# A change to a kernel

A Trainium2 kernel in raw Bass. Each change is traced through the code before it is run; then its result is given, and at the end why.

## The inputs

From the reference program:

~~~python
kernel_name = 'mk_gnn_preln_d1_gnn_r32_d9c630'
~~~

The reference program's inputs, by name, type and shape:

~~~text
x: float32 [500, 256]
src: int32 [16500]
dst: int32 [16500]
edge_attr_128: float32 [16500, 128]
edge_weight: float32 [16500]
L0_gnn_w1: float32 [256, 64]
L0_gnn_b1: float32 [64]
L0_gnn_kw1: float32 [128, 32]
L0_gnn_kb1: float32 [32]
L0_gnn_kw2: float32 [32, 4160]
L0_gnn_kb2: float32 [4160]
L0_gnn_w2: float32 [64, 256]
L0_gnn_b2: float32 [256]
L0_gnn_g_in: float32 [256]
L0_gnn_be_in: float32 [256]
L0_gnn_m_in: float32 [256]
L0_gnn_v_in: float32 [256]
L0_gnn_g_msg: float32 [64]
L0_gnn_be_msg: float32 [64]
L0_gnn_m_msg: float32 [64]
L0_gnn_v_msg: float32 [64]
L0_gnn_g_upd: float32 [64]
L0_gnn_be_upd: float32 [64]
L0_gnn_m_upd: float32 [64]
L0_gnn_v_upd: float32 [64]
L0_gnn_g_out: float32 [256]
L0_gnn_be_out: float32 [256]
L0_gnn_m_out: float32 [256]
L0_gnn_v_out: float32 [256]
~~~

## The kernel

This version passes the check below. Parts that the changes do not touch are left out, as marked.

~~~python
import concourse.bass as bass
from concourse import mybir
from contextlib import ExitStack
N, D, E, H, KH, DE = 500, 256, 16500, 64, 32, 128
P = 128
TILES = -(-E // P)
QT = 4
HT = QT // 2
GQ = 4
GT = QT * GQ
GROUPS = TILES // GT
assert TILES == GROUPS * GT + 1
FQUADS = GROUPS * GQ
QUADS = FQUADS + 1
PAIRS = 2 * FQUADS + 1
HALVES = 4
WIN = 2 * HALVES
C1 = KH + 1
RW = HALVES * C1
TW = RW + WIN
ODD_B, MAIN, EVEN_B = 0, 2, C1 + 2
CA = EVEN_B + 2
AW = N // 2 + HALVES - 1
NC, NP = 4, N // 4
SETTLED = 5
UPD_PART = 3
UPDATES = 6
SWEEPS = -(-N // WIN)
LEAD = 3
SPEC = 2
BEFORE = LEAD + 1
EDGE_STEPS = BEFORE + GROUPS - LEAD
SLOTS = LEAD + 1
FULL_NP = 112
AM_SPLIT = CA // 2
K_EVEN, K_ODD, K_BLOCKS = C1, C1 + 1, C1 + 2
K_PARTS = (0, 9, 18, 27, K_BLOCKS)
UPD_STEPS = 1 + (C1 + 1) // 2
WARM_FRONT = 28
K_LOADS = 16 * (len(K_PARTS) - 1)
YQ_BEFORE = LEAD * GQ + 1
SRC_PARTS = (GQ, GQ, 2 * GQ, 2 * GQ, 2 * GQ)
SRC_BEHIND = (LEAD, LEAD + 2, LEAD + 3)
assert sum(SRC_PARTS) == FQUADS
BN_EPS = LN_EPS = 1e-5
MID = (WIN - 1) / 2
SETS = 6
IN, MSG, UPD, OUT = slice(0, 2), 2, 3, slice(4, 6)
COLS = 5 * SETS + 1
PARAMS = 2 * H + KH + COLS + TILES + P + NC + H
def gnn_kernel(nc, x, src_row, src_first, src_dst, params, ea_t, kmat, w2t, out):
    fp32, bf16, i16, i32, u32 = (mybir.dt.float32, mybir.dt.bfloat16, mybir.dt.int16, mybir.dt.int32,
                                 mybir.dt.uint32)
    ALU = mybir.AluOpType
    ACT = mybir.ActivationFunctionType
    AX = mybir.AxisListType
    ds = bass.ds
    table = nc.dram_tensor("m_table", (2 * N, P), fp32).ap()
    with ExitStack() as ctx:
        def sb(name, shape, dt=fp32):
            return ctx.enter_context(nc.sbuf_tensor(name, shape, dt))
        def pb(name, shape, dt=fp32):
            return ctx.enter_context(nc.psum_tensor(name, shape, dt))
        def sem(name):
            return ctx.enter_context(nc.semaphore(name))
# ... lines 66 to 78 left out
            (last - P - NC - TILES, last - P - NC),
            (last - P - NC, last - NC),
            (last - NC, last),
            (last, PARAMS)))
        kb1c = colp[:, COLS - 1:COLS]
        kbd = sb("kbd", [P, K_BLOCKS, H])
        w2t_s = sb("w2t_s", [P, 2, P])
        var = sb("var", [P, SETS])
        sd = sb("sd", [P, SETS])
        rs = sb("rs", [P, SETS])
        nt = sb("nt", [P, SETS])
        scl = sb("scl", [P, SETS])
        bia = sb("bia", [P, SETS])
        w2e = sb("w2e", [P, D])
        shift = sb("shift", [P, D])
        diag = sb("diag", [P, 2, 2, P])
        ones_wide = sb("ones_wide", [P, P])
        yr = sb("yr", [P, 2, QT * P])
        zero = sb("zero", [P, 1])
        st = sb("st", [NP, NC, 6])
        mv = sb("mv", [NP, NC, 2])
        lv = sb("lv", [NP, NC])
        lsd = sb("lsd", [NP, NC])
        lrs = sb("lrs", [NP, NC])
        lnt = sb("lnt", [NP, NC])
        lnb = sb("lnb", [NP, NC])
        h = sb("h", [NP, NC, D])
        lit = sb("lit", [P, 2, N])
        mt = sb("mt", [P, N // 2])
        m3 = sb("m3", [NP, NC, 3, H], bf16)
        mrem = sb("mrem", [NP, NC, H])
        mrem2 = sb("mrem2", [NP, NC, H])
        mtab = sb("mtab", [NP, NC, 2, P])
        nid = sb("nid", [P, NC, HT * P], i16)
        odd = sb("odd", [P, 2, TILES], i32)
        par_i, tpar_i = odd[:, 0, :], odd[:, 1, :]
        par = sb("par", [P, TILES, 2])
        gidx = sb("gidx", [P, TILES], i32)
        base = sb("base", [P, TILES])
        half_f = sb("half_f", [1, TILES - 1 + GT])
        half_i = sb("half_i", [1, TILES - 1 + GT], i32)
        rel = sb("rel", [P, TILES])
        base_i = sb("base_i", [P, TILES], i32)
        rel_i = sb("rel_i", [P, TILES], i32)
        off = rel
        worst = sb("worst", [P, 1])
        bad = sb("bad", [P, 1])
        back_in = sb("back_in", [P, TILES - SETTLED * GT])
        late = sb("late", [P, 1])
        ones = sb("ones", [P, 1])
        root_of_one = sb("root_of_one", [P, 1])
        flag = sb("flag", [1, 1], i32)
        wsel = sb("wsel", [P, TILES, 2, HALVES])
        wa = sb("wa", [P, TILES, HALVES])
        rsb = sb("rsb", [P, TILES, KH])
        rq = sb("rq", [P, GQ, QT, H])
        ohx = sb("ohx", [NP, SPEC, NC, HT * P], bf16)
        oh = sb("oh", [NP, GQ, NC, HT * P], bf16)
        sg = sb("sg", [P, GQ, HT, P])
        sm = sb("sm", [P, 2, HT, 2, H])
        rhs = sb("rhs", [P, 2, QT, C1, HALVES])
        am = sb("am", [P, CA, AW])
        idle = sb("idle", [P, 512], bf16)
        updt = lit[:, 0, 0:N // 2]
        usum = lit[:, 1, :].rearrange("p (c b n) -> p c b n", c=2, b=2)
        outs = h[:].rearrange("p (c b) d -> p c b d", b=2)
        pf = pb("pf", [P, 2, 512])
        pr = pb("pr", [P, 2, 512])
        pa = pb("pa", [P, 4, 512])
        ld = {k: sem("ld_" + k) for k in ("x", "first", "src0", "src1", "src2", "src3", "src4", "ends", "k", "w2", "prm",
                                          "ea_last")}
        ea_pre = [sem(f"ea_pre{i}") for i in range(2 * LEAD)]
        ea_in = [sem(f"ea_in{i}") for i in range(GROUPS - LEAD)]
        gathered = [sem(f"gathered{i}") for i in range(GQ)]
        dv = sem("dv")
        win_step = sem("win_step")
        cleared = sem("cleared")
        ones_ready = sem("ones_ready")
        idle_ready = sem("idle_ready")
        stats_ready = sem("stats_ready")
        roots_ready = sem("roots_ready")
        scales_ready = sem("scales_ready")
        h_ready = sem("h_ready")
        h_last_ready = sem("h_last_ready")
        hT_ready = sem("hT_ready")
        li_ready = sem("li_ready")
        z_ready = sem("z_ready")
        mt_ready = sem("mt_ready")
        mT_ready = sem("mT_ready")
        m3_ready = sem("m3_ready")
        mT_again = sem("mT_again")
        mtab_ready = sem("mtab_ready")
        table_sent = sem("table_sent")
        ids_ready = sem("ids_ready")
        bad_ready = sem("bad_ready")
        nid_ready = sem("nid_ready")
        flag_ready = sem("flag_ready")
        odd_ready = sem("odd_ready")
        index_step = sem("index_step")
        places_ready = sem("places_ready")
        gather_may_start = sem("gather_may_start")
        y_made = sem("y_made")
        y_rectified = sem("y_rectified")
        y_turned = sem("y_turned")
        edge_taken = sem("edge_taken")
        r_ready = sem("r_ready")
        onehot_ready = sem("onehot_ready")
        extra_ready = sem("extra_ready")
        front_done = sem("front_done")
        sm_ready = sem("sm_ready")
        rhs_ready = sem("rhs_ready")
        back_done = sem("back_done")
        added = sem("added")
        sweep_done = sem("sweep_done")
        first_half_made = sem("first_half_made")
        u_done = sem("u_done")
        halves_copied = sem("halves_copied")
        halves_summed = sem("halves_summed")
        updt_ready = sem("updt_ready")
        diag_ready = sem("diag_ready")
        shift_ready = sem("shift_ready")
        xb_ready = sem("xb_ready")
        w2e_ready = sem("w2e_ready")
        out_mm = sem("out_mm")
        out_ready = sem("out_ready")
        out_sent = sem("out_sent")
        block = ctx.enter_context(nc.Block())
        def y_bank(number):
            return pa[:, 2, :] if number == 1 else pr[:, 0, :]
        def out_bank(rows):
            return pf[0:NP, 1 - rows, rows * D:(rows + 1) * D] if rows < 2 else pa[0:NP, rows, 0:D]
        def load_flag(eng):
            eng.wait_ge(flag_ready, 1)
            return eng.value_load(flag[0:1, 0:1], min_val=0, max_val=P)
# ... lines 213 to 232 left out
        def _(sp):
# ... lines 234 to 236 left out
            def load_src(part):
                cols = slice(sum(SRC_PARTS[:part]) * HT * P, sum(SRC_PARTS[:part + 1]) * HT * P)
                sp.dma_start(srcb[:, cols], src_row[:, cols].to_broadcast([P, SRC_PARTS[part] * HT * P])
                             ).then_inc(ld[f"src{part}"], 16)
# ... lines 241 to 252 left out
            for g in range(LEAD + 1, GROUPS):
                sp.wait_ge(y_made, YQ_BEFORE + (g - LEAD) * GQ)
                sp.dma_start(ea[:, g % SLOTS, :], ea_t[:, g * GT * P:(g + 1) * GT * P]).then_inc(ea_in[g - LEAD], 16)
                blocks = slice(K_PARTS[g - SLOTS], K_PARTS[g - SLOTS + 1])
                sp.dma_start(kbd[:, blocks, :], kmat[:, blocks, :]).then_inc(ld["k"], 16)
                if g in SRC_BEHIND:
                    load_src(2 + SRC_BEHIND.index(g))
# ... lines 260 to 264 left out
        def _(pool):
            nc.gpsimd.memset(am[:, 0:AM_SPLIT, :], 0.0).then_inc(cleared, 1)
            def step(ins):
                done[0] += 1
                ins.then_inc(index_step, 1)
                pool.wait_ge(index_step, done[0])
            done = [0]
            pool.wait_ge(ld["ends"], 16)
            pool.wait_ge(odd_ready, 1)
            step(nc.gpsimd.tensor_tensor(base_i[:], tile_i, tpar_i, ALU.subtract))
            step(nc.gpsimd.tensor_tensor(rel_i[:], dste, base_i[:], ALU.subtract))
            nc.gpsimd.tensor_copy(rel[:], rel_i[:]).then_inc(places_ready, 1)
            step(nc.gpsimd.tensor_copy(base[:], base_i[:]))
            step(nc.gpsimd.tensor_copy(par[:, :, 1], par_i))
            nc.gpsimd.tensor_scalar(par[:, :, 0], par[:, :, 1], -1.0, 1.0, ALU.mult, ALU.add)
            step(nc.gpsimd.tensor_scalar(gidx[:], srce, 2.0, None, ALU.mult))
            step(nc.gpsimd.tensor_tensor(gidx[:], gidx[:], par_i, ALU.add))
            nc.gpsimd.tensor_scalar(half_f[:, 0:SETTLED * GT], base[0:1, 0:SETTLED * GT], 0.5, None, ALU.mult)
            step(nc.gpsimd.tensor_scalar(half_f[:, SETTLED * GT:TILES], base[0:1, SETTLED * GT:], 0.5, float(NP),
                                         ALU.mult, ALU.max))
            nc.gpsimd.tensor_copy(half_i[:], half_f[:]).then_inc(ids_ready, 1)
# ... lines 286 to 308 left out
        def _(act):
# ... lines 310 to 313 left out
            nc.scalar.copy(am[:, AM_SPLIT:, :], zero[:].unsqueeze(2).to_broadcast([P, CA - AM_SPLIT, AW])
                           ).then_inc(cleared, 1)
            def rectify(number, quads, buf, bank, parts=P, width=QT * P):
                act.wait_ge(y_made, quads)
                nc.scalar.activation(buf[0:parts, 0:width], bank[0:parts, 0:width], ACT.Relu,
                                     bias=kb1c[0:parts]).then_inc(y_rectified, 1)
            def store_r(t0, number, tiles=GT):
                act.wait_ge(y_turned, number + 1)
                if tiles == GT:
                    nc.scalar.copy(rsb[:, ds(t0, GT), :].rearrange("p (j i) c -> p i j c", i=QT),
                                   pr[:, 1, :].rearrange("p (i j c) -> p i j c", i=QT, j=GQ)).then_inc(edge_taken, 1)
                else:
                    nc.scalar.copy(rsb[:, t0, :], pr[:, 1, 0:KH]).then_inc(edge_taken, 1)
# ... lines 327 to 331 left out
            def node_numbers(pair):
                at = slice(2 * pair, 2 * pair + 2)
                nc.scalar.copy(nid[:, at, :], pcols[:, at].unsqueeze(2).to_broadcast([P, 2, HT * P])).then_inc(nid_ready, 1)
# ... lines 335 to 345 left out
            act.wait_ge(z_ready, 1)
            nc.scalar.activation(mt[:], pa[:, 0, 0:N // 2], ACT.Relu, scale=scl[:, MSG:MSG + 1],
                                 bias=bia[:, MSG:MSG + 1]).then_inc(mt_ready, 1)
            rectify(0, GQ, yr[:, 0], y_bank(0))
            act.wait_ge(mT_again, 1)
            mp = pa[0:NP, 3, 0:NC * H].rearrange("p (c k) -> p c k", k=H)
            for b in range(2):
                ins = nc.scalar.copy(mtab[:, :, b, b * H:(b + 1) * H], mp)
# ... lines 354 to 359 left out
            def sweep(s):
                f0, p0, t0 = s * FQUADS, s * PAIRS, s * TILES
                first_sweep = isinstance(s, int)
                def take_r(tile, qi, slot, tiles=QT, first=False):
                    if not first:
                        act.wait_ge(back_done, p0 + 2 * (qi - 3))
                    nc.scalar.copy(rq[:, slot, 0:tiles, 0:KH], rsb[:, ds(tile, tiles), :]).then_inc(r_ready, 1)
                def place_messages(qi, tile, pq, first=False):
                    act.wait_ge(front_done, f0 + (qi + 1))
# ... lines 369 to 397 left out
                            store_r((LEAD - 1) * GT, LEAD - 1)
                        if early and q == 1:
                            store_r(TILES - 1, LEAD, 1)
                        if edge and q == 2:
                            act.wait_ge(y_turned, g - 1 + BEFORE)
                            rectify(g - 1 + BEFORE, g * GQ + YQ_BEFORE, yr[:, 1], y_bank(0))
                        if edge and q == GQ - 1:
                            store_r(g * GT + (LEAD - 1) * GT, g - 1 + BEFORE)
                act.wait_ge(edge_taken, 1 if first_sweep else EDGE_STEPS)
                for q in range(2):
                    take_r(q * QT, q, q, first=True)
                place_messages(0, HT, 0, first=True)
                if first_sweep:
                    for a in range(2):
                        for j, v in enumerate((scl, bia)):
                            ins = nc.scalar.activation(diag[:, j, a, :], ident, ACT.Copy, scale=v[:, 4 + a:5 + a])
                    ins.then_inc(diag_ready, 1)
                    rectify(2, 3 * GQ, yr[:, 0], y_bank(2))
                    store_r(GT, 1)
                group(0, first=True, early=first_sweep)
                if first_sweep:
                    with act.Fori(1, GROUPS - LEAD + 1) as g:
                        group(g, edge=True)
                    with act.Fori(GROUPS - LEAD + 1, GROUPS - 1) as g:
                        group(g)
                else:
                    with act.Fori(1, GROUPS - 1) as g:
                        group(g)
                group(GROUPS - 1, last=True)
            act.wait_ge(ids_ready, 1)
            sweep(0)
            missed = load_flag(act)
            def ending():
                for c in range(2):
                    act.wait_ge(u_done, c + 1)
                    nc.scalar.copy(usum[:, c], pr[:, :, c * P:c * P + NP]).then_inc(halves_copied, 1)
                    act.wait_ge(halves_summed, c + 1)
                    nc.scalar.activation(updt[:, c * NP:(c + 1) * NP], pf[:, c, 0:NP], ACT.Relu,
                                         scale=scl[:, UPD:UPD + 1], bias=bia[:, UPD:UPD + 1]).then_inc(updt_ready, 1)
                for c in range(2):
                    act.wait_ge(out_ready, 2 * c + 2)
                    act.dma_start(out_rows_of[rest, c], outs[rest, c]).then_inc(out_sent, 16)
            finish(act, missed, sweep, ending)
        @block.vector
        def _(dve):
            done = [0]
            def step(ins):
                done[0] += 1
                ins.then_inc(dv, 1)
                dve.wait_ge(dv, done[0])
            def inverse_root(r, s, v, t):
                step(nc.vector.reciprocal(r, s))
                step(nc.vector.scalar_tensor_tensor(out=t, in0=r, scalar=-0.5, in1=r, op0=ALU.mult, op1=ALU.mult))
                step(nc.vector.tensor_tensor(t, t, v, ALU.mult))
                step(nc.vector.scalar_tensor_tensor(out=r, in0=t, scalar=1.5, in1=r, op0=ALU.add, op1=ALU.mult))
            nc.vector.memset(idle[:], 0.0).then_inc(idle_ready, 1)
            nc.vector.memset(zero[:], 0.0)
            nc.vector.memset(ones[:], 1.0).then_inc(ones_ready, 1)
            nc.vector.memset(ones_wide[:], 1.0)
            nc.vector.memset(mtab[:], 0.0)
            nc.vector.memset(half_f[:], 0.0)
            step(nc.vector.memset(rq[:], 0.0))
            nc.vector.memset(rq[:, :, :, KH:C1], 1.0)
            dve.wait_ge(ld["x"], 32)
            for c in range(NC):
                ins = nc.vector.bn_stats(st[:, c, :], xs[:, c // 2, c % 2, :])
            step(ins)
            for c in range(NC):
                ins = nc.vector.bn_aggr(mv[:, c, :], st[:, c, :])
            step(ins)
            nc.vector.tensor_scalar_add(lv[:], mv[:, :, 1], LN_EPS).then_inc(stats_ready, 1)
            dve.wait_ge(ld["prm"], 16)
            nc.vector.tensor_scalar_add(var[:], colp[:, 3 * SETS:4 * SETS], BN_EPS).then_inc(stats_ready, 1)
            dve.wait_ge(ld["ends"], 16)
            nc.vector.tensor_single_scalar(odd[:], ends[:, 1:3, :], 1, op=ALU.bitwise_and).then_inc(odd_ready, 1)
            dve.wait_ge(roots_ready, 1)
            dve.wait_ge(stats_ready, 2)
            inverse_root(lrs[:], lsd[:], lv[:], lnt[:])
            nc.vector.scalar_tensor_tensor(out=lnb[:], in0=mv[:, :, 0], scalar=-1.0, in1=lrs[:], op0=ALU.mult,
                                           op1=ALU.mult).then_inc(scales_ready, 1)
            dve.wait_ge(scales_ready, 1)
            end = NC - 1
            step(nc.vector.tensor_scalar(h[:, end, :], xs[:, end // 2, end % 2, :], lrs[:, end:NC], lnb[:, end:NC],
                                         ALU.mult, ALU.add))
            nc.vector.tensor_scalar_max(h[:, end, :], h[:, end, :], 0.0).then_inc(h_last_ready, 1)
            dve.wait_ge(roots_ready, 2)
            inverse_root(rs[:], sd[:], var[:], nt[:])
            step(nc.vector.tensor_tensor(scl[:], colp[:, 0:SETS], rs[:], ALU.mult))
            step(nc.vector.tensor_tensor(nt[:], colp[:, 2 * SETS:3 * SETS], colp[:, 4 * SETS:5 * SETS], ALU.subtract))
            step(nc.vector.tensor_tensor(nt[:], nt[:], scl[:], ALU.mult))
            nc.vector.tensor_tensor(bia[:], colp[:, SETS:2 * SETS], nt[:], ALU.subtract).then_inc(scales_ready, 1)
            def slot_weights():
                for a in range(HALVES):
                    for b in range(2):
                        ins = nc.vector.scalar_tensor_tensor(out=wsel[:, :, b, a], in0=rel[:],
                                                             scalar=float(2 * a + b), in1=we[:],
                                                             op0=ALU.is_equal, op1=ALU.mult)
                return ins
            def half_weights():
                return nc.vector.tensor_tensor(wa[:], wsel[:, :, 0, :], wsel[:, :, 1, :], ALU.add)
            def make_m3():
                dve.wait_ge(mT_ready, 1)
                mp = pa[0:NP, 1, 0:NC * H].rearrange("p (c k) -> p c k", k=H)
                nc.vector.tensor_copy(m3[:, :, 0, :], mp).then_inc(m3_ready, 1)
                dve.wait_ge(m3_ready, 1)
                step(nc.vector.tensor_tensor(mrem[:], mp, m3[:, :, 0, :], ALU.subtract))
                nc.vector.tensor_copy(m3[:, :, 1, :], mrem[:]).then_inc(m3_ready, 1)
                dve.wait_ge(m3_ready, 2)
                step(nc.vector.tensor_tensor(mrem2[:], mrem[:], m3[:, :, 1, :], ALU.subtract))
                nc.vector.tensor_copy(m3[:, :, 2, :], mrem2[:]).then_inc(m3_ready, 1)
            def mark_far():
                step(nc.vector.tensor_scalar_add(off[:], rel[:], -MID))
                step(nc.vector.tensor_tensor(off[:], off[:], off[:], ALU.mult))
                step(nc.vector.reduce_max(worst[:], off[:], AX.X))
            def mark_misses():
                nc.vector.tensor_scalar(back_in[:], base[:, SETTLED * GT:], float(2 * NP), None, ALU.is_lt)
                step(nc.vector.tensor_scalar(bad[:], worst[:], MID * MID + 0.5, None, ALU.is_gt))
                step(nc.vector.reduce_max(late[:], back_in[:], AX.X))
                nc.vector.tensor_tensor(bad[:], bad[:], late[:], ALU.max).then_inc(bad_ready, 1)
            regs = [dve.alloc_register(f"half{t}") for t in range(GT + 1)]
            def sweep(s):
                f0, q0, p0, a0 = s * FQUADS, s * QUADS, s * PAIRS, s * TILES
                first_sweep = isinstance(s, int)
                def one_hot(qi, slot, chunks=range(NC), first=False):
                    if chunks[0] == 0 and not first:
                        dve.wait_ge(front_done, f0 + (qi - 3))
                    n, at = len(chunks), slice(chunks[0], chunks[-1] + 1)
                    ins = nc.vector.tensor_tensor(
                        oh[:, slot, at, :],
                        srcb[0:NP, ds(qi * (HT * P), HT * P)].unsqueeze(1).to_broadcast([NP, n, HT * P]),
                        nid[0:NP, at, :], ALU.is_equal)
                    if chunks[-1] == NC - 1:
                        ins.then_inc(onehot_ready, 1)
                def outer(t0, qi, q, h, tiles=HT, first=False):
                    if h == 0:
                        dve.wait_ge(r_ready, q0 + (qi + 1))
                    if not first:
                        dve.wait_ge(back_done, p0 + 2 * (qi - 2) + (h + 1))
                    at = slice(h * HT, h * HT + tiles)
                    nc.vector.tensor_tensor(
                        rhs[:, q % 2, at], rq[:, q % GQ, at, 0:C1].unsqueeze(3).to_broadcast([P, tiles, C1, HALVES]),
                        wa[:, ds(t0 + h * HT, tiles), :].unsqueeze(2).to_broadcast([P, tiles, C1, HALVES]),
                        ALU.mult).then_inc(rhs_ready, 1)
                def load_places(t0):
                    dve.reg_load(regs[:], half_i[0:1, ds(t0, GT + 1)])
                def places(first, tiles=QT):
                    return [dve.snap(r, min_val=0, max_val=AW - HALVES) for r in regs[first:first + tiles]]
                def add(place, qi, q, t, first=False):
                    if t % HT == 0:
                        dve.wait_ge(back_done, p0 + 2 * qi + (t // HT + 1))
                    if not (first and t == 0 and first_sweep):
                        dve.wait_ge(added, a0 + QT * qi + t)
                    blocks = slice(ODD_B, EVEN_B) if t % 2 else slice(MAIN, CA)
                    win = am[:, blocks, ds(place, HALVES)]
                    got = pa[:, 2 * (q % 2) + t // HT, t % HT * TW:(t % HT + 1) * TW]
                    nc.vector.tensor_tensor(win, win, got.rearrange("p (c a) -> p c a", a=HALVES),
                                            ALU.add).then_inc(added, 1)
# ... lines 555 to 571 left out
                def extra_one_hot(q):
                    nc.vector.tensor_tensor(
                        ohx[:, q], srcx[0:NP, q * HT * P:(q + 1) * HT * P].unsqueeze(1).to_broadcast([NP, NC, HT * P]),
                        nid[0:NP], ALU.is_equal).then_inc(extra_ready, 1)
                def add_shift(c):
                    dve.wait_ge(shift_ready, 1)
                    nc.vector.tensor_tensor(xs[:, c], xs[:, c], shift[0:NP].unsqueeze(1).to_broadcast([NP, 2, D]), ALU.add
                                            ).then_inc(xb_ready, 1)
                def first_outers(q):
                    for h in range(2):
                        outer(q * QT, q, q, h, first=True)
                if first_sweep:
                    dve.wait_ge(places_ready, 1)
                    step(slot_weights())
                    dve.wait_ge(nid_ready, 2)
                    dve.wait_ge(ld["first"], 16)
# ... lines 588 to 590 left out
                    make_m3()
                    step(half_weights())
                    one_hot(1, 1, first=True)
                    extra_one_hot(1)
# ... lines 595 to 620 left out
                dve.wait_ge(added, a0 + TILES)
            sweep(0)
            dve.sem_inc(sweep_done, 1)
            missed = load_flag(dve)
            def ending():
                dve.wait_ge(xb_ready, 2)
                for c in range(NC):
                    dve.wait_ge(out_mm, c + 1)
                    nc.vector.tensor_tensor(outs[:, c // 2, c % 2, :], xs[:, c // 2, c % 2, :],
                                            out_bank(c), ALU.add).then_inc(out_ready, 1)
            with dve.If(missed < 1):
                ending()
            with dve.Else():
                dve.wait_ge(first_half_made, 1)
                nc.vector.memset(am[:], 0.0)
                nc.vector.memset(base[:], float(-WIN))
                nc.vector.memset(half_f[:], float(-HALVES)).then_inc(win_step, 1)
                with dve.Fori(1, SWEEPS + 1) as s:
                    dve.wait_ge(sweep_done, s)
                    dve.wait_ge(win_step, s * 4 - 3)
                    nc.vector.tensor_scalar_add(half_f[:], half_f[:], float(HALVES))
                    nc.vector.tensor_scalar_add(base[:], base[:], float(WIN)).then_inc(win_step, 1)
                    dve.wait_ge(win_step, s * 4 - 2)
                    nc.vector.tensor_copy(half_i[:], half_f[:])
                    nc.vector.tensor_tensor(rel[:], dste, base[:], ALU.subtract).then_inc(win_step, 1)
                    dve.wait_ge(win_step, s * 4 - 1)
                    slot_weights().then_inc(win_step, 1)
                    dve.wait_ge(win_step, s * 4)
                    half_weights().then_inc(win_step, 1)
                    dve.wait_ge(win_step, s * 4 + 1)
                    sweep(s)
                    dve.sem_inc(sweep_done, 1)
                ending()
            dve.end_ifs()
        @block.tensor
        def _(pe):
            def edge_quad(j, ea_quad, bank, width=QT * P):
                nc.tensor.matmul(bank[j * KH:(j + 1) * KH, 0:width], kw1s, ea_quad, start=True, stop=True,
                                 tile_position=(0, j * KH)).then_inc(y_made, 1)
            def turn(number, buf, parts=P, tiles=QT):
                pe.wait_ge(y_rectified, number + 1)
                if not isinstance(number, int) or number > 0:
                    pe.wait_ge(edge_taken, number)
                for i in range(tiles):
                    ins = nc.tensor.transpose(pr[:, 1, i * P:i * P + parts], buf[0:parts, i * P:(i + 1) * P],
                                              ident[0:parts, 0:parts])
                ins.then_inc(y_turned, 1)
            def early_quads(g, quads):
                for j in quads:
                    if j % 2 == 0:
                        pe.wait_ge(ea_pre[2 * g + j // 2], 16)
                    edge_quad(j, ea[:, g, j * QT * P:(j + 1) * QT * P], y_bank(g))
            def keep_busy(times, bank):
                for i in range(times):
                    nc.tensor.matmul(bank, idle[:, 0:P], idle[:], start=True, stop=True)
            pe.wait_ge(idle_ready, 1)
            keep_busy(WARM_FRONT, pa[:, 3, :])
            pe.wait_ge(ld["prm"], 16)
            for i, c in enumerate((0, 1, NC - 1, 2)):
                if c == NC - 1:
                    pe.wait_ge(h_last_ready, 1)
                else:
                    pe.wait_ge(h_ready, c + 1)
                at = (c % 2 * 2 + c // 2) * NP
                for a in range(2):
                    ins = nc.tensor.transpose(pf[:, a, at:at + NP], h[:, c, a * P:(a + 1) * P],
                                              ident[0:NP, 0:NP])
            ins.then_inc(hT_ready, 1)
            for a in range(2):
                pe.wait_ge(li_ready, a + 1)
                for b in range(2):
                    ins = nc.tensor.matmul(pa[b * H:(b + 1) * H, 0, 0:N // 2], w1s[:, a * H:(a + 1) * H],
                                           lit[:, a, b * (N // 2):(b + 1) * (N // 2)], start=a == 0, stop=a == 1,
                                           tile_position=(0, b * H))
            ins.then_inc(z_ready, 1)
            early_quads(0, range(GQ))
            def turn_m(bank):
                for i in range(2):
                    ins = nc.tensor.transpose(bank[0:NP, i * P:(i + 1) * P], mt[:, i * NP:(i + 1) * NP], ident)
                return ins
            pe.wait_ge(mt_ready, 1)
            turn_m(pa[:, 1, :]).then_inc(mT_ready, 1)
            turn_m(pa[:, 3, :]).then_inc(mT_again, 1)
            early_quads(1, range(GQ))
            turn(0, yr[:, 0])
            def out_layer_scale():
                pe.wait_ge(diag_ready, 1)
                pe.wait_ge(ld["w2"], 16)
                for a in range(2):
                    nc.tensor.matmul(pf[:, SPEC % 2, D + a * P:D + (a + 1) * P], w2t_s[:, a, :], diag[:, 0, a, :],
                                     start=True, stop=True)
            def out_layer_shift():
                for a in range(2):
                    nc.tensor.matmul(pf[:, (SPEC + 1) % 2, D + a * P:D + (a + 1) * P], ones_wide[:], diag[:, 1, a, :],
                                     start=True, stop=True)
            def count_misses():
                pe.wait_ge(bad_ready, 1)
                nc.tensor.matmul(pf[0:1, SPEC % 2, D - 1:D], bad[:], ones[:], start=True, stop=True)
            def update(half, steps):
                nodes = slice(half * NP, (half + 1) * NP)
                into = slice(half * P, half * P + NP)
                for i in steps:
                    if i == 0:
                        for b in range(2):
                            for j, (k0, at) in enumerate(((K_EVEN, EVEN_B), (K_ODD, ODD_B))):
                                ins = nc.tensor.matmul(pr[j * H:(j + 1) * H, b, into], kbd[:, k0, :], am[:, at + b, nodes],
                                                       start=True, stop=False, tile_position=(0, j * H))
                    else:
                        for j in range(2):
                            c = 2 * (i - 1) + j
                            if c < C1:
                                for b in range(2):
                                    rows = slice(b * H, (b + 1) * H)
                                    ins = nc.tensor.matmul(pr[j * H:(j + 1) * H, b, into], kbd[rows, c, :],
                                                           am[rows, MAIN + c, nodes], start=False, stop=c >= C1 - 2,
                                                           tile_position=(b * H, j * H))
                return ins
            def sweep(s):
                f0, q0, p0 = s * FQUADS, s * QUADS, s * PAIRS
                first_sweep = isinstance(s, int)
                def front(qi, slot, first=False):
                    pe.wait_ge(onehot_ready, f0 + (qi + 1))
                    if not first:
                        pe.wait_ge(sm_ready, f0 + (qi - 1))
                    pq = slot % 2
                    spec = first_sweep and isinstance(qi, int) and qi < SPEC
                    if spec:
                        pe.wait_ge(extra_ready, qi + 1)
                    if first_sweep and isinstance(qi, int) and qi == SPEC + 2:
                        pe.wait_ge(w2e_ready, 1)
                        count_misses()
                    if first_sweep and isinstance(qi, int) and qi == SPEC + 3:
                        pe.wait_ge(shift_ready, 1)
                    if first_sweep and isinstance(qi, int) and qi == SPEC + 4:
                        pe.wait_ge(flag_ready, 1)
                    if first_sweep and isinstance(qi, int) and qi == SPEC:
                        out_layer_scale()
                    if first_sweep and isinstance(qi, int) and qi == SPEC + 1:
                        out_layer_shift()
                    for part in range(3):
                        if first_sweep and first:
                            pe.wait_ge(m3_ready, part + 1)
                    for t in range(QT if spec else HT):
                        made = oh[:, slot] if t < HT else ohx[:, qi]
                        for c in range(NC):
                            for part in range(3):
                                ins = nc.tensor.matmul(pf[:, pq, t * H:(t + 1) * H],
                                                       made[:, c, t % HT * P:(t % HT + 1) * P], m3[:, c, part, :],
                                                       start=c == 0 and part == 0, stop=c == NC - 1 and part == 2)
                    ins.then_inc(front_done, 1)
                def back(g, qi, q, tiles=QT, first=False):
                    pq, slot = q % 2, q % GQ
                    for h in range(-(-tiles // HT)):
                        n = min(tiles, HT)
                        if h == 0:
                            visits = (g + 1) * (16 * HT) if tiles == QT else GROUPS * 16 * HT + 16
                            visits -= 16 * HT if slot < SPEC else 0
                            if first_sweep and qi < SPEC:
                                pe.wait_ge(sm_ready, qi + 1)
                            else:
                                pe.wait_ge(gathered[slot], s * (GROUPS * 16 * HT + 16 * (slot == 0)) + visits)
                            pe.wait_ge(r_ready, q0 + (qi + 1))
                        else:
                            pe.wait_ge(sm_ready, f0 + (qi + 1))
                        pe.wait_ge(rhs_ready, p0 + 2 * qi + (h + 1))
                        if not first:
                            pe.wait_ge(added, s * TILES + QT * (qi - 2) + (h + 1) * HT)
                        bank = pa[:, 2 * pq + h, :]
                        for i in range(n):
                            messages = sg[:, slot, i, :] if h == 0 else sm[:, pq, i].rearrange("p b k -> p (b k)")
                            at = i * (RW + 2 * WIN)
                            nc.tensor.matmul(bank[:, at:at + RW], messages,
                                             rhs[:, pq, h * HT + i].rearrange("p c a -> p (c a)"),
                                             start=True, stop=True)
                        nc.tensor.matmul(bank[:, RW:RW + n * WIN],
                                         rq[:, slot, h * HT:(h + 1) * HT, :].rearrange("p t c -> p (t c)"),
                                         wsel[:, ds(g * GT + (q * QT + h * HT), n), :, :]
                                         .rearrange("p t b a -> p (t b a)"),
                                         start=True, stop=True).then_inc(back_done, 1)
                def group(g, first=False, last=False, edge=False, updates=False, early=False):
                    for q in range(GQ):
                        qi = g * GQ + q
                        if not (last and q == GQ - 1):
                            front(qi + 1, (q + 1) % GQ, first=first and q == 0)
                        if early and q == 0:
                            pe.wait_ge(y_rectified, LEAD)
                            pe.wait_ge(ld["ea_last"], 16)
                            edge_quad(0, ea_last[:], y_bank(LEAD), P)
                            turn(LEAD - 1, yr[:, (LEAD - 1) % 2])
                        if early and q == 1:
                            turn(LEAD, yr[:, 1], KH, 1)
                        if edge and q == 1:
                            pe.wait_ge(y_rectified, g - 1 + BEFORE)
                            pe.wait_ge(ea_in[g - 1], 16)
                            for j in range(GQ):
                                edge_quad(j, ea[:, (g - 1 + LEAD) % SLOTS, j * QT * P:(j + 1) * QT * P], y_bank(0))
                        if edge and q == GQ - 1:
                            turn(g - 1 + BEFORE, yr[:, 1])
                        back(g, qi, q, first=first and q < 2)
                        part = (g - SETTLED - 1) * GQ + q if updates else -1
                        part = -1 if part >= UPDATES else part
                        if part == 0:
                            pe.wait_ge(added, SETTLED * GT)
                            pe.wait_ge(edge_taken, EDGE_STEPS)
                            pe.wait_ge(ld["k"], K_LOADS)
                        if part >= 0:
                            ins = update(0, range(part * UPD_PART, (part + 1) * UPD_PART))
                            if part == UPDATES - 1:
                                ins.then_inc(first_half_made, 1)
                if first_sweep:
                    pe.wait_ge(y_rectified, 1)
                    early_quads(2, range(GQ))
                front(0, 0, first=True)
                if first_sweep:
                    turn(1, yr[:, 1])
                group(0, first=True, early=first_sweep)
                if first_sweep:
                    for g in range(1, SETTLED):
                        group(g, edge=True)
                    for g in range(SETTLED, GROUPS):
                        group(g, last=g == GROUPS - 1, edge=g <= GROUPS - LEAD, updates=True)
                else:
                    with pe.Fori(1, GROUPS - 1) as g:
                        group(g)
                    group(GROUPS - 1, last=True)
                back(GROUPS - 1, FQUADS, GQ, 1)
            def redo_first_half():
                update(0, range(UPD_STEPS)).then_inc(first_half_made, 1)
                pe.wait_ge(first_half_made, 2)
            def out_rows(c):
                pe.wait_ge(updt_ready, c + 1)
                for b in range(2):
                    nc.tensor.matmul(out_bank(2 * c + b), updt[b * H:(b + 1) * H, c * NP:(c + 1) * NP],
                                     w2e[b * H:(b + 1) * H, :], start=True, stop=True).then_inc(out_mm, 1)
            def sum_halves(c):
                pe.wait_ge(halves_copied, c + 1)
                if c:
                    pe.wait_ge(out_ready, 2)
                for b in range(2):
                    ins = nc.tensor.matmul(pf[b * H:(b + 1) * H, c, 0:NP], pair_sum, usum[:, c, b, :],
                                           start=True, stop=True, tile_position=(0, b * H))
                ins.then_inc(halves_summed, 1)
            def ending():
                pe.wait_ge(first_half_made, 1)
                pe.sem_inc(u_done, 1)
                sum_halves(0)
                out_rows(0)
                pe.wait_ge(sweep_done, 1)
                update(1, range(UPD_STEPS)).then_inc(u_done, 1)
                sum_halves(1)
                out_rows(1)
            sweep(0)
            missed = load_flag(pe)
            finish(pe, missed, sweep, ending, redo_first_half)
def kernel(x, src, dst, edge_attr_128, edge_weight, **params):
    import numpy as np
    import concourse.bacc as bacc
    from concourse import mybir as mb
    from concourse.bass_utils import run_bass_kernel_spmd
    low = lambda v: np.ascontiguousarray(v).view(np.int16)[::v.itemsize // 2]
    p = {k[len("L0_gnn_"):]: np.asarray(v) for k, v in params.items()}
    src, dst, w = np.asarray(src), np.asarray(dst), np.asarray(edge_weight)
    pad = TILES * P - E
    src = np.concatenate([src, np.zeros(pad, src.dtype)])
    dst = np.concatenate([dst, np.repeat(dst[-1:], pad)])
    w = np.concatenate([w, np.zeros(pad, w.dtype)])
    kern = np.concatenate([p["kw2"], p["kb2"][None]]).reshape(C1, H + 1, H)
    twice = lambda v: np.concatenate([v, v])
    none = np.zeros(P, np.float32)
    cols = [c for k in ("g", "be", "m", "v") for c in
            (p[k + "_in"][:P], p[k + "_in"][P:], twice(p[k + "_msg"]), twice(p[k + "_upd"]),
             p[k + "_out"][:P], p[k + "_out"][P:])]
    cols += [none, none, twice(p["b1"]), none, p["b2"][:P], p["b2"][P:], np.tile(p["kb1"], GQ)]
    kmat = np.zeros((P, K_BLOCKS, H), kern.dtype)
    for b in range(2):
        kmat[b * H:(b + 1) * H, 0:C1] = kern[:, 1:, :].transpose(2, 0, 1)
    kmat[0:C1, K_EVEN] = kern[:, 0, :]
    kmat[H:H + C1, K_ODD] = kern[:, 0, :]
    w2t = p["w2"].T.reshape(2, P, H).transpose(1, 0, 2)
    arrays = {
        "x": np.asarray(x),
        "src_row": low(src)[:FQUADS * QT * P].reshape(FQUADS, 2, HT * P)[:, 1].reshape(1, -1),
        "src_first": low(src)[:SPEC * QT * P].reshape(SPEC, 2, HT * P)[:, 0].reshape(1, -1),
        "src_dst": np.stack([src.reshape(TILES, P).T, dst.reshape(TILES, P).T,
                             np.broadcast_to(dst[None, ::P], (P, TILES))], axis=1),
        "params": np.concatenate([p["w1"].reshape(2, P, H).transpose(1, 0, 2).reshape(P, 2 * H), p["kw1"],
                                  np.stack(cols, axis=1), w.reshape(TILES, P).T, np.eye(P, dtype=np.float32),
                                  np.stack([2 * np.arange(P) + 2 * NP * (c // 2) + c % 2 for c in range(NC)], axis=1)
                                  .astype(np.float32),
                                  np.tile(np.eye(H, dtype=np.float32), (2, 1))], axis=1),
        "ea_t": np.concatenate([np.asarray(edge_attr_128), np.zeros((pad, DE), np.float32)]).T,
        "kmat": kmat, "w2t": np.concatenate([w2t, w2t], axis=2).reshape(P, 2 * P),
    }
    arrays = {"in_" + k: np.ascontiguousarray(v) for k, v in arrays.items()}
    nc = bacc.Bacc("TRN2", target_bir_lowering=False, num_devices=1)
    args = [nc.dram_tensor(k, v.shape, mb.dt.from_np(v.dtype), kind="ExternalInput").ap() for k, v in arrays.items()]
    args.append(nc.dram_tensor("out_x", (N, D), mb.dt.float32, kind="ExternalOutput").ap())
    gnn_kernel(nc, *args)
    r = run_bass_kernel_spmd(nc, [arrays], core_ids=[0])
    return r.results[0]["out_x"]
~~~

## The check

Each version is built for the chip and then run in the instruction-level simulator with its race detector on. The run must end, and the outputs must be finite and agree with the reference within bounds. A version can fail by a data race, a semaphore race, a deadlock, NaN or inf, wrong values, a read of memory that it has not written, or a refusal by the build. The simulator fills memory that was never written with NaN and refuses most reads of bytes that still belong to an earlier tile.

## Change 1, to the kernel above

~~~diff
--- before.py
+++ after.py
@@ -131,7 +131,7 @@
         wsel = sb("wsel", [P, TILES, 2, HALVES])
         wa = sb("wa", [P, TILES, HALVES])
         rsb = sb("rsb", [P, TILES, KH])
-        rq = sb("rq", [P, GQ, QT, H])
+        rq = sb("rq", [P, GQ, QT, C1])
         ohx = sb("ohx", [NP, SPEC, NC, HT * P], bf16)
         oh = sb("oh", [NP, GQ, NC, HT * P], bf16)
         sg = sb("sg", [P, GQ, HT, P])
@@ -153,6 +153,7 @@
         dv = sem("dv")
         win_step = sem("win_step")
         cleared = sem("cleared")
+        unused_clear = sem("unused_clear")
         ones_ready = sem("ones_ready")
         idle_ready = sem("idle_ready")
         stats_ready = sem("stats_ready")
@@ -456,8 +457,8 @@
             nc.vector.memset(ones_wide[:], 1.0)
             nc.vector.memset(mtab[:], 0.0)
             nc.vector.memset(half_f[:], 0.0)
-            step(nc.vector.memset(rq[:], 0.0))
             nc.vector.memset(rq[:, :, :, KH:C1], 1.0)
+            nc.vector.memset(pa[H:P, :, RW:RW + 2 * WIN], 0.0).then_inc(unused_clear, 1)
             dve.wait_ge(ld["x"], 32)
             for c in range(NC):
                 ins = nc.vector.bn_stats(st[:, c, :], xs[:, c // 2, c % 2, :])
@@ -792,7 +793,7 @@
                             nc.tensor.matmul(bank[:, at:at + RW], messages,
                                              rhs[:, pq, h * HT + i].rearrange("p c a -> p (c a)"),
                                              start=True, stop=True)
-                        nc.tensor.matmul(bank[:, RW:RW + n * WIN],
+                        nc.tensor.matmul(bank[0:HT * C1, RW:RW + n * WIN],
                                          rq[:, slot, h * HT:(h + 1) * HT, :].rearrange("p t c -> p (t c)"),
                                          wsel[:, ds(g * GT + (q * QT + h * HT), n), :, :]
                                          .rearrange("p t b a -> p (t b a)"),
@@ -895,7 +896,7 @@
     for b in range(2):
         kmat[b * H:(b + 1) * H, 0:C1] = kern[:, 1:, :].transpose(2, 0, 1)
     kmat[0:C1, K_EVEN] = kern[:, 0, :]
-    kmat[H:H + C1, K_ODD] = kern[:, 0, :]
+    kmat[C1:2 * C1, K_ODD] = kern[:, 0, :]
     w2t = p["w2"].T.reshape(2, P, H).transpose(1, 0, 2)
     arrays = {
         "x": np.asarray(x),
~~~

### Trace

1. The diff, in order.
   - `rq` shrinks from `[P, GQ, QT, H]` to `[P, GQ, QT, C1]`, so 64 to 33 columns per tile.
   - A semaphore `unused_clear` is added.
   - On the vector queue, `step(nc.vector.memset(rq[:], 0.0))` goes. A memset of `pa[H:P, :, RW:RW + 2 * WIN]` comes in: partitions 64..127, all four banks, columns 132..147. It increments `unused_clear`.
   - The window matmul in `back` writes `bank[0:HT * C1, ...]`, partitions 0..65, instead of all 128.
   - `kmat[..., K_ODD]` takes its rows at 33..65 instead of 64..96.

2. Does the shape of `rq` fit its users? `take_r` writes `0:KH`, the ones go to `KH:C1`, and `outer` reads `0:C1`; all lie inside 33 columns. The window matmul's stationary operand is `rq[:, slot, h*HT:(h+1)*HT, :]`, 2 × 33 = 66 columns, and its output has 66 partitions. That agrees. Every column now has a writer without the zero memset. In the final `back(GROUPS - 1, FQUADS, GQ, 1)`, slot 0 is used, tile 1's columns hold an earlier quad's finite values, and n = 1 takes only 8 moving columns.

3. Does the row move agree with the update? Tile 0 of a half lands on rows 0..32 and tile 1 on rows 33..65. `K_EVEN` keeps rows 0..32; `K_ODD` now has 33..65, and every other row of those two blocks is zero from `np.zeros`. The cross products (tile 0's rows with tile 1's window columns) meet zero weights. The arithmetic holds provided the rest of `am` is finite.

4. Who supplies rows 66..127 of the window columns? `add` reads `pa[:, ...]` over all partitions. With TW = 140, t = 0 takes columns 0..139 and t = 1 takes 140..279, so columns 132..147 are read on all 128 rows. The matmul no longer fills rows 66..127, and the new memset is there to do so. Later early writers put other values there: `y_bank(1)` fills bank 2, z covers bank 0 to column 249, and `turn_m` covers rows 0..124 of bank 1. Those are finite values, and zero weights remove them. Rows 125..127 of bank 1 rest on the memset. Values close well.

5. Is the memset legal? It is an fp32 VectorE write to PSUM starting at partition 64. The Trainium skill's PSUM page lets VectorE write 4-byte dtypes there, so neither dtype nor engine is at fault.

6. Who else touches those banks when the memset runs? The vector queue begins with `memset(idle[:], 0.0).then_inc(idle_ready, 1)`, then zero, ones, ones_wide, mtab, half_f, the rq ones, and the new memset. No wait stands before it. The tensor queue begins with `pe.wait_ge(idle_ready, 1)` and `keep_busy(WARM_FRONT, pa[:, 3, :])`. That is 28 matmuls, each writing all 512 columns and 128 partitions of bank 3, including rows 64..127 at columns 132..147.

7. Does anything order the two? `idle_ready` reaches 1 at the first vector instruction, seven instructions before the new memset. After it PE is free to issue trip 0, a middle trip 14 and trip 27 of `keep_busy` without another wait; its next wait, `ld["prm"]`, follows all 28. In the other direction the vector engine's first printed wait is `dve.wait_ge(ld["x"], 32)`, after the memset. `unused_clear` is incremented once and no added line waits on it; as a new name it cannot have a wait in unchanged lines. The two writes of bank 3 are therefore unordered, on the same bytes. Both store zero, but that does not order them. The Trainium skill's PSUM page says a TensorE write and a VectorE write in one bank and quadrant at once raise an error, and that the hardware does not arbitrate.

8. Are banks 0 to 2 exposed as well? Their first printed PE writers come after `h_last_ready`, which a much later vector instruction increments following several `step` waits on the same queue. Bank 3 has no such event before its first writer.

9. Does removing the `step` leave an orphan count? `done[0]` is bumped inside `step`, so the later `dv` targets shift together. No deadlock arises there.

10. Ranking: the layout and weights are consistent, and the finite-value concern closes. The unordered bank 3 writes in step 7 are present on every schedule, since no event links them, and come at the very start. The race detector is expected to report the new vector memset against the warm-up matmuls.

Verdict before the run: it fails with a data race (chance of passing: 5 in 100).

### Result

The version failed with a data race.

~~~text
PsumBankConflict: PSUM bank conflict (core 0): PE WRITE(pa) and the earlier DVE WRITE(pa) both use PSUM bank 7, partitions 64-95, and nothing orders them: the earlier instruction is DVE instruction #8 and engine PE is only synchronized with DVE instructions through #1.
Prior Instruction I-1443 : DVE Memset out=[dt.float32@pa_set+131204:[[2048, 64], [512, 4], [1, 16]]] mode=Const constant=0  update:S[unused_clear]++1
Current Instruction I-4728 :  PE Matmult wait:S[idle_ready]>=1 out=[dt.float32@pa_set+1536:[[2048, 128], [1, 512]]] in=[dt.bfloat16@idle_set:[[512, 128], [1, 512]], dt.bfloat16@idle_set:[[512, 128], [1, 128]]] start_tensor_calc=True stop_tensor_calc=True tile_size=(128, 128) tile_position=(0, 0) 
~~~

## Trying a fix

Step 7 found this: DVE #8 is the `unused_clear` memset of `pa`, and the PE write at +1536 is a `keep_busy` matmul on `pa[:, 3, :]`, PSUM bank 7, ordered only behind DVE #1, `idle_ready`. PE has to wait for `unused_clear` before its first `pa` write.

~~~diff
--- before.py
+++ after.py
@@ -676,4 +676,5 @@
                     nc.tensor.matmul(bank, idle[:, 0:P], idle[:], start=True, stop=True)
             pe.wait_ge(idle_ready, 1)
+            pe.wait_ge(unused_clear, 1)
             keep_busy(WARM_FRONT, pa[:, 3, :])
             pe.wait_ge(ld["prm"], 16)
~~~

The increment sits on the memset itself, so every PE write of `pa` now follows its completion, in all four banks. No printed wait stands before the memset on the vector queue, so no deadlock is expected. Rows 66 to 127 keep finite values, and `K_ODD` matches rows 33 to 65. The remaining risk is a second fault that the early stop hid: a left-out user of the old row layout, or rows never written. Chance of passing: 88 in 100.

The patched version passed the check.

The run confirms that the wait removes the reported conflict and that no second fault shows in the simulator; the patched version was not run on a chip. The patch cures the fault and keeps the whole change. It gives up the overlap of the warm-up with the memsets from `zero` through `pa`. Aiming the warm-up at a `pf` bank, with the wait before the first `pa` write, is another place to mend, not run.

## Why change 1 failed

The Trainium skill's PSUM page gives the deciding rule: two engines' accesses to one bank and quadrant, reads as well as writes, must be ordered, whatever bytes or values they touch. In the passing kernel the window matmul itself filled all 128 partitions, so no vector write to `pa` was needed.

A chip is probably harmed too. By the skill's rates, 28 matmuls of 512 columns take between about 6 µs (all warm) and 12 µs (all cold), while the intervening memsets stream about 1,300 elements at one per cycle, so the memset probably lands inside the warm-up and raises `PSUM_COLLISION`.

The trace in hindsight. Steps 6 and 7 decided it, and both hold; they rested on no left-out lines.

The patched version keeps the smaller `rq`, the 66-row output and the moved weights and passes, which settles in the simulator the layout and finite-value questions of steps 2 to 4. The legality question of step 5 is settled for the build, and the `dv` count of step 9 for deadlock. Step 8's ordering of banks 0 to 2 in the failing version was not separately run.

To carry over. When a change adds a VectorE clear of PSUM banks, find the first TensorE write to each bank, warm-up matmuls included, and check that the two are ordered wherever they share a bank and quadrant. A wait before the TensorE write does this if it covers the clear's own increment or one that follows the clear's completion; an earlier increment on the same queue does not. A wait that holds the clear until the TensorE write has completed orders them too, where the clear may come second.
